# A change to a kernel

A Trainium2 kernel in raw Bass. Each change is traced through the code before it is run; then its result is given, and at the end why.

## The inputs

From the reference program:

~~~python
kernel_name = 'mk_lm_tower_d2_tok_ids256_r4_7c9a2e'
~~~

The reference program's inputs, by name, type and shape:

~~~text
x: int32 [64, 256]
L0_tok_emb_table: float32 [256, 64]
L0_tok_W1: float32 [64, 128]
L0_tok_b1: float32 [64]
L0_tok_W2: float32 [64, 64]
L0_tok_b2: float32 [64]
L0_tok_gamma: float32 [64]
L0_tok_beta: float32 [64]
L0_attn_x_mix: float32 [6, 64]
L0_attn_W_r: float32 [64, 64]
L0_attn_W_k: float32 [64, 64]
L0_attn_W_v: float32 [64, 64]
L0_attn_W_o: float32 [64, 64]
L0_attn_A_w: float32 [64, 64]
L0_attn_B_w: float32 [64, 64]
L0_attn_b_w: float32 [64]
L0_attn_A_a: float32 [64, 64]
L0_attn_B_a: float32 [64, 64]
L0_attn_b_a: float32 [64]
L0_attn_A_g: float32 [64, 128]
L0_attn_B_g: float32 [128, 64]
L0_attn_k_k: float32 [64]
L0_attn_k_a: float32 [64]
L0_attn_r_k: float32 [64]
L0_attn_gn_w: float32 [64]
L0_attn_gn_b: float32 [64]
L0_ffn_gamma: float32 [64]
L0_ffn_beta: float32 [64]
L0_ffn_Wr: float32 [64, 8]
L0_ffn_br: float32 [8]
L0_ffn_W1: float32 [8, 64, 128]
L0_ffn_b1: float32 [8, 128]
L0_ffn_W2: float32 [8, 128, 64]
L0_ffn_b2: float32 [8, 64]
L1_attn_qkv_w: float32 [64, 192]
L1_attn_qkv_b: float32 [192]
L1_attn_proj_w: float32 [64, 64]
L1_attn_proj_b: float32 [64]
L1_ffn_W_gat: float32 [64, 16]
L1_ffn_att_src: float32 [4, 4]
L1_ffn_att_dst: float32 [4, 4]
L1_ffn_b_gat: float32 [16]
L1_ffn_ln_gamma: float32 [16]
L1_ffn_ln_beta: float32 [16]
L1_ffn_W1: float32 [4, 64, 128]
L1_ffn_b1: float32 [4, 128]
L1_ffn_W2: float32 [4, 128, 64]
L1_ffn_b2: float32 [4, 64]
L1_ffn_edge_index: int32 [2, 262144]
~~~

## The kernel

This version passes the check below. Parts that the changes do not touch are left out, as marked.

~~~python
from contextlib import ExitStack
import numpy as np
import concourse.bass as bass
from concourse import mybir
ALU=mybir.AluOpType; ACT=mybir.ActivationFunctionType; AX=mybir.AxisListType
F32=mybir.dt.float32; I32=mybir.dt.int32; U32=mybir.dt.uint32; BF16=mybir.dt.bfloat16
P=128; D=64; M=16384; NT=M//P; EPS=1e-5
HALVES=[(0,slice(0,D)),(1,slice(D,P))]
GI=16
AI=32
T=256; C=64; NC=T//C; LANES=2; ITERS=64//2//LANES
DECAY=-0.6065306597126334
PE_STEPS="xg proj glin zz ss vtok gtk BKt At bon G1 G2 L p2 x2 p4 x4 p8 x8 EE MKV E2 Z0 Z1 W W1T Sp0 O0 U1 Sp1 O1 U2 Sp2 O2 U3 O3 h0 yT wo".split()
ACT_STEPS="xs th za sgt tw ta t1 sq e1 e3 lnk rn V gts BKs Ats bons p2s p4s p8s EEs MKVs E2s Z0s W1Ts S1 S2 S3 Os osq lnv rstd h0s yTs".split()
# ... lines 15 to 21 stand in the diff
CW=64; NCH=RC//CW; NB=3; FPC=2
OOB=float(1<<20)
BIG=1e30
ROW=24
KBIAS=0x20000000
LOC=11; XL=7
NV=2*NT; CA=960; NCA=CA//CW; PA=P*CA; CB=RC-CA
PARTS=((0,64),(64,128))
NORMS=(((0,32),(32,64)),((64,96),(96,128)))
# ... lines 31 to 37 left out
        self.ps=banks; self.pe=pe; self.act=act; self.dve=dve; self.first=first
# ... lines 39 to 49 left out
def sort_plan():
    net=[kind for kind,d,up in network()]+["move"]
    at=0; ready=0.0
    def take(now,most):
        nonlocal at,ready
        n=m=0
        while n<most and at<len(net) and now>=ready:
            now+=2.4; n+=1
            if net[at]=="move": ready=now+20.0; m+=1
            at+=1
        return n,m
# ... lines 61 to 68 left out
def prog(nc, x, embT_d, w1T_d, tb1_d, w2T_d, rows_d, proj_d, wv_d, ag_d, lora_d, bg_d, wo_d, cols_d,
         gam_d, wr_d, br_d, w1_d, b1_d, w2_d, b2_d, qkv_d, proj1_d, wg_d, att_d, lw1_d, lb1_d, lw2_d, lb2_d, fin_d, edges, out):
    with ExitStack() as ctx:
        sb=lambda n,s,d=F32: ctx.enter_context(nc.sbuf_tensor(n,s,d))
        pt=lambda n,s,d=F32: ctx.enter_context(nc.psum_tensor(n,s,d))
        sem=lambda n: ctx.enter_context(nc.semaphore(n))
# ... lines 75 to 78 left out
        H=sb("h_res",[P,NT,D]); ident=sb("ident",[P,P]); ones_f=sb("ones_f",[P,P])
        A0=0; C0=12164; D0=31620; TOTAL=42300; S0=TOTAL-2*RC
        arena=sb("arena",[P,TOTAL])
        def bump(off,end):
            at=[off]
            def take(shape,dt=F32):
                n=int(np.prod(shape)); n=n if dt!=BF16 else (n+1)//2
                v=arena[:,at[0]:at[0]+n]; at[0]+=n
                assert at[0]<=end,(at[0],end)
                if dt!=F32: v=v.bitcast(dt)
                if len(shape)==2: v=v.rearrange("p (a b) -> p a b",b=shape[1])
                if len(shape)==3: v=v.rearrange("p (a b c) -> p a b c",b=shape[1],c=shape[2])
                return v
            take.at=at
            return take
        PS=[pt(f"bank{k}",[P,512]) for k in range(8)]
# ... lines 95 to 115 left out
        s_ld=sem("edges_loaded"); s_const=sem("constants_ready"); s_v=sem("dve_step"); s_key=sem("keys_ready")
        s_sd=sem("sort_block_ready"); s_st=sem("sort_block_stored"); s_sl=sem("sort_block_loaded")
        s_ks=sem("keys_and_pivots_stored"); s_fr=sem("row_edges_loaded"); s_sp=sem("row_steps_ready"); s_sm=sem("row_steps_multiplied"); s_sq=sem("pivots_counted"); s_i2=sem("search_indices_ready"); s_ln=[sem(f"search_rows_gathered_{b}") for b in range(2)]; s_lu=sem("search_rows_used"); s_kr=sem("keys_rearranged"); s_gx=sem("edge_sources_ready")
        s_eps=sem("end_positions_ready"); s_ep=sem("end_positions_stored"); s_epl=sem("start_positions_loaded"); s_zf=sem("zeros_for_terms_ready"); s_zs=sem("terms_zeroed")
        s_gi=sem("scatter_positions_ready"); s_ri=sem("row_indices_ready"); s_ads=sem("dst_terms_scattered"); s_adl=sem("dst_terms_loaded"); s_d0=sem("first_dst_gathered")
        s_gat=[sem(f"gathered_{k}") for k in range(NB)]; s_sum=sem("sums_ready"); s_sst=[sem(f"sums_stored_{k}") for k in range(NB)]
        s_ga=[sem(f"early_gathered_{b}") for b in range(2)]; s_spl=[sem(f"early_spilled_{b}") for b in range(2)]
        s_al=[sem(f"early_loaded_{b}") for b in range(2)]; s_ast=[sem(f"early_sums_stored_{b}") for b in range(2)]; s_am=sem("attn1_constants_set")
        s_xa=sem("exp_arguments_ready"); s_xd=sem("exp_done"); s_ct=sem("carry_ready"); s_cp=sem("carry_transposed"); s_ca=sem("carry_exp_arguments"); s_ce=sem("carry_exp_done")
        s_fg=sem("first_ends_gathered"); s_fw2=sem("first_ends_ready"); s_fs=sem("first_ends_scattered"); s_eg=[sem(f"ends_gathered_{g}") for g in range(NT//32)]
        s_na=sem("node_exp_arguments"); s_ne=sem("node_exp_done")
        TA=PARTS[0][1]
        def spans(*ivs):
            ivs=[list(iv) for iv in ivs]
            def take(shape,dt=F32):
                n=int(np.prod(shape))
                for iv in ivs:
                    if iv[0]+n<=iv[1]:
                        iv[0]+=n
                        return bump(iv[0]-n,iv[0])(shape,dt)
                assert False,(shape,ivs)
# ... lines 137 to 139 left out
        first=bump(AX0,AX0+2*CW*ROW)
# ... lines 141 to 152 left out
        s_tv=sem("table_variance")
# ... lines 154 to 157 left out
        L=[]
        for l in range(LANES):
            B=Lane(PS[4*l:4*l+4],sem(f"pe_step_{l}"),sem(f"act_step_{l}"),sem(f"dve_step_{l}"),1); L.append(B)
            B.ld=sem(f"tokens_loaded_{l}"); B.tk=tks[l]
# ... lines 162 to 171 left out
        s_w=sem("weights_loaded"); s_c=sem("masks_ready");
        s_t=sem("table_matmul"); s_ta=sem("table_act"); s_tt=sem("table_ready"); s_out=sem("out_stored"); s_z=sem("zeros_ready"); s_g=sem("pool_chain")
        col=lambda n: cols[:,COLS.index(n):COLS.index(n)+1]
        STEPS=dict(pe=PE_STEPS,act=ACT_STEPS,dve=DVE_STEPS)
        def mk(eng,me):
            def wait(l,i,*names):
                for e,st,sm in (("pe",PE_STEPS,L[l].pe),("act",ACT_STEPS,L[l].act),("dve",DVE_STEPS,L[l].dve)):
                    at=[st.index(nm.split(":")[1]) for nm in names if nm.split(":")[0]==e]
                    if at: eng.wait_ge(sm,i*len(st)+max(at)+(2 if e=="dve" else 1))
            return wait
        halves=HALVES
        s_mc=sem("layer_masks_and_node_iota_ready")
        con=bump(W0,W2)
# ... lines 185 to 193 stand in the diff
        lst=sb("ln_stat",[P,4,NT])
        s_la=sem("norm_to_act"); s_lb=sem("norm_from_act"); s_lc=sem("norm_log")
        def lanes(pref,n,banks,first=0):
            return [Lane(PS[l*banks:(l+1)*banks],sem(f"{pref}_pe_{l}"),sem(f"{pref}_act_{l}"),sem(f"{pref}_dve_{l}"),first) for l in range(n)]
        big=bump(A0,A0+3072); xTp=[rows_at(A0+3072,(t1-t0)//2,P) for t0,t1 in PARTS]
        take=bump(C0+8192,AX0)
        GC=40; lgs=take([GC,8]); t8=take([GC,8]); q0=take([GC,8]); q1=take([GC,8]); lg2=take([GC,8])
        m1=take([GC]); m2=take([GC]); i1=take([GC]); dd0=take([GC]); w12=take([2,GC]); iom=take([8])
        wfa=take([NT+4,8]); gT=take([5,512])
        FL=[]
        for l in range(2):
            B=Lane(PS[4*l:4*l+4],None,None,None,0); FL.append(B)
            B.hT=big([2,512]); B.acc=take([2,512]); B.tm=(take,big)[l]([2,512])
            B.G=bump(C0+4096*l,C0+4096*l+4096)([2,4,512])
            B.h,B.y,B.bk=(sem(f"ffn0_{n}_{l}") for n in ("hidden","expert_out","turned_back"))
            B.ge,B.mu,B.ad,B.ha=(sem(f"ffn0_{n}_{l}") for n in ("gelu","gated","added","result_added"))
            B.gl=[sem(f"ffn0_gates_loaded_{l}{b}") for b in range(2)]
        s_xn=sem("ffn0_norm_half"); s_xt=sem("ffn0_turned"); s_xs=sem("ffn0_turned_copied"); s_lg=sem("ffn0_logits"); s_gd=sem("ffn0_gate_difference"); s_gt=sem("ffn0_gate_tanh")
        s_gw=sem("ffn0_gates"); s_wt=sem("ffn0_gates_turned"); s_ws=sem("ffn0_gates_copied"); s_gst=[sem(f"ffn0_gates_stored_{c}") for c in range(2)]; NK=NT//8
        AL=lanes("attn1",4,2,first=1); take=bump(C0+8192,AX0)
# ... lines 214 to 222 stand in the diff
            B.xT=take([512]); B.hT=take([2,512]); B.ys=take([2,512])
        s_xst=[sem("xT_stored_0"),sem("xT_stored_1")]; s_tst=[sem("table_stored_0"),sem("table_stored_1")]
        s_xld=[sem("xT_loaded_0"),sem("xT_loaded_1")]; s_yst=[[sem(f"y{q}_stored_{l}") for l in range(2)] for q in range(2)]
        s_fw=sem("layer0_weights_loaded"); s_w2=sem("layer1_weights_loaded")
        def need(eng,B,steps,i,*names,gate=False):
            for e,sm in (("pe",B.pe),("act",B.act),("dve",B.dve)):
                at=[steps[e].index(nm.split(":")[1]) for nm in names if nm.split(":")[0]==e]
                if at: eng.wait_ge(sm,i*len(steps[e])+max(at)+1+(B.first if e=="dve" else 0))
        def ended(eng,L,steps,iters):
            for B in L:
                for e,sm in (("pe",B.pe),("act",B.act),("dve",B.dve)):
                    eng.wait_ge(sm,iters*len(steps[e])+(B.first if e=="dve" else 0))
# ... lines 235 to 246 left out
        s_th=sem("gate_difference_ready"); s_tw=sem("gate_tanh_ready"); s_yl=[sem("y_loaded_0"),sem("y_loaded_1")]; s_yu=sem("y_used"); s_fn=sem("tokens_ready"); s_fv=sem("final_variance"); s_fl=sem("final_log"); s_fr2=sem("final_rstd")
        s_fin=sem("final_rows_loaded")
# ... lines 249 to 253 left out
        x4=xTd.rearrange("(n p) t -> p n t",p=D); y4=yd.rearrange("(n p) (q f) -> p n q f",p=P,q=2)
        @block.sync
        def _(sp):
# ... lines 257 to 265 left out
            sp.dma_start(ad_e.rearrange("(p a b) f -> p a (b f)",p=P,a=16),zfill.unsqueeze(1).broadcast_to((P,16,512))).then_inc(s_zs,16)
            sp.dma_start(tbl.rearrange("(p a b) f -> p a (b f)",p=P,a=8),zfill[:,0:384].unsqueeze(1).broadcast_to((P,8,384))).then_inc(s_zs,16)
            moved=[0]
            def sort_moves(count):
                for _ in range(count):
                    moved[0]+=1; n=moved[0]
                    sp.wait_ge(s_sd,n)
                    if n<=2*XL:
                        k=merge_at((n+1)//2,(n+1)%2)
                        sp.dma_start(sort2,K[k]).then_inc(s_st,16)
                        sp.wait_ge(s_st,16*n)
                        sp.dma_start(K[1-k].rearrange("p (q l) -> p q l",l=16),sortx).then_inc(s_sl,16)
            sort_moves(sum(m for row in REC_AT for _,m in row))
            for l in range(LANES):
                sp.wait_ge(L[l].ld,16*(ITA+1))
                sp.wait_ge(L[l].dve,ITA*len(DVE_STEPS)+1); sp.wait_ge(L[l].pe,ITA*len(PE_STEPS)); sp.wait_ge(L[l].act,ITA*len(ACT_STEPS))
            for dst,src in [(fgam,gam_d),(fwr,wr_d),(fbr,br_d),(fw1,w1_d),(fb1,b1_d),(fw2,w2_d)]:
                sp.dma_start(dst,src).then_inc(s_fw,16)
            with nc.allow_non_contiguous_dma(reason="one bias per partition"):
# ... lines 285 to 291 stand in the diff
            for part,(t0,t1) in enumerate(PARTS):
                k0,k1=t0//8,t1//8; b0,b1=k0//2,k1//2
                if part==0: sort_moves(sum(m for _,m in PRE_AT))
                sp.wait_ge(s_ws,b1)
                for j in range(4): sp.dma_start(gd[j,:,b0:b1,:],gT[32*j:32*j+8,0:b1-b0,:]).then_inc(s_gst[part],16)
                sp.wait_ge(s_xt,k1); sp.wait_ge(s_gst[part],64)
                for k in range(k0,k1):
                    for l,B in enumerate(FL):
                        if k>=2: sp.wait_ge(B.mu,4*(k-1))
                        for h,s in HALVES:
                            sp.dma_start(B.G[s,k%2,:,:],gd[(k%2)*2+l].rearrange("(q a) b t -> a q b t",a=2)[h^l,:,k//2,:].unsqueeze(0).broadcast_to((D,4,512))).then_inc(B.gl[k%2],16)
                    if part==0 and k: sort_moves(sum(m for _,m in FFN_AT[k-1]))
                if part==0:
                    sort_moves(2*XL+1-moved[0])
                    sp.dma_start(keys2,K[0]).then_inc(s_ks,16)
                    sp.dma_start(pvp[1:P,:],pv[0:P-1,:]).then_inc(s_ks,16)
                    sp.dma_start(ep_d[0:1].unsqueeze(0),zrow[:,:]).then_inc(s_ep,16)
                    sp.wait_ge(s_ks,32)
                    with nc.allow_non_contiguous_dma(reason="one word per row"):
                        sp.dma_start(prevk[1:P,0:1],keys_d[0:PA-CA].rearrange("(p c) -> p c",c=CA)[:,CA-1:CA]).then_inc(s_fr,16)
                        sp.dma_start(prevk[:,1:2],keys_d[PA-1:NE-1].rearrange("(p c) -> p c",c=CB)[:,0:1]).then_inc(s_fr,16)
                        sp.dma_start(klast[:,:],keys_d[PA-1:PA].unsqueeze(0).bitcast(I32)).then_inc(s_fr,16)
# ... lines 314 to 327 stand in the diff
                        sp.dma_start(ep_d[1:NV*P+1].rearrange("(t q) -> q t",q=P),endp).then_inc(s_ep,16)
                        sp.wait_ge(s_ep,32)
                        sp.dma_start(startp,ep_d[0:NV*P].rearrange("(t q) -> q t",q=P)).then_inc(s_epl,16)
            def y_load(i):
                for l in range(2):
                    if i: need(sp,YL[l],Y_STEPS,i-1,"pe:h3")
                    sp.dma_start(YL[l].xT[0:D].unsqueeze(1),x4[:,i*2+l:i*2+l+1,:]).then_inc(s_xld[l],16)
# ... lines 335 to 363 left out
            def y_in(i,first):
                for b in range(2):
                    if not first: sp.wait_ge(s_yu,2*i+b-1)
                    sp.dma_start(yb[b],yv[:,bass.ds((i*2+b)*8,8),:]).then_inc(s_yl[b],16)
# ... lines 368 to 371 left out
            sp.dma_start(out.rearrange("(n p) f -> p n f",p=P), H[:,:,:]).then_inc(s_out,16)
            sp.wait_ge(s_out,16)
        @block.gpsimd
        def _(pool):
            G=nc.gpsimd; n=[0]
            def lk(ins):
                n[0]+=1; ins.then_inc(s_g,1); pool.wait_ge(s_g,n[0])
# ... lines 379 to 407 left out
            for r in range(8):
                if r>=2: pool.wait_ge(s_lu,r-1)
                rows=land[r%2].rearrange("p (t w) -> p t w",w=64)
                for u in range(32):
                    t=32*r+u
                    G.indirect_dma_start(out=rows[:,u,:],out_offset=None,in_=keysb,in_offset=bass.IndirectOffsetOnAxis(ap=idx2[:,t:t+1],axis=0)).then_inc(s_ln[r%2],16)
            pool.wait_ge(s_gx,1)
            stored=pool.value_load(glim[0:1,0:1],min_val=16*PARTS[0][1]//8,max_val=16*GI)
            for l in range(2):
                pool.wait_ge(s_tst[l],stored)
# ... lines 418 to 422 left out
            for j in range(NCA):
                if j>=2: pool.wait_ge(s_spl[j%2],16*(j//2))
                for c in range(CW):
                    G.indirect_dma_start(out=early_b[j%2][:,c,:],out_offset=None,in_=tbl,
                        in_offset=bass.IndirectOffsetOnAxis(ap=gidx[:,j*CW+c:j*CW+c+1],axis=0)).then_inc(s_ga[j%2],16)
                    if j and c==CW//4: spill(j-1)
# ... lines 429 to 435 stand in the diff
                            in_=nodeG[:,t,20:24],in_offset=None,bounds_check=NE-1,oob_is_err=False).then_inc(s_ads,16)
            for l in range(2): pool.wait_ge(s_tst[l],16*GI)
            pool.wait_ge(s_ri,1)
            for h in range(2): G.indirect_dma_start(out=dst0[:,h,:],out_offset=None,in_=tbl,in_offset=bass.IndirectOffsetOnAxis(ap=didx[:,h:h+1],axis=0)).then_inc(s_d0,16)
            for j in range(NCH-NCA):
                if j>=NB: pool.wait_ge(s_sst[j%NB],16*(j//NB))
                for c in range(CW):
                    G.indirect_dma_start(out=rch[:,j%NB,c,:],out_offset=None,in_=tbl,
                        in_offset=bass.IndirectOffsetOnAxis(ap=gidx[:,CA+j*CW+c:CA+j*CW+c+1],axis=0)).then_inc(s_gat[j%NB],16)
            for b in range(2): pool.wait_ge(s_ast[b],16*len(range(b,NCA,2)))
            for k in range(NB): pool.wait_ge(s_sst[k],16*len(range(k,NCH-NCA,NB)))
            for h in range(2): G.indirect_dma_start(out=fixr[:,h,:],out_offset=None,in_=sums_d,in_offset=bass.IndirectOffsetOnAxis(ap=fidx[:,h:h+1],axis=0)).then_inc(s_fg,16)
            pool.wait_ge(s_fw2,1)
            for h in range(2): G.indirect_dma_start(out=sums_d,out_offset=bass.IndirectOffsetOnAxis(ap=fidx[:,h:h+1],axis=0),in_=fixr[:,h,:],in_offset=None).then_inc(s_fs,16)
            pool.wait_ge(s_fs,32)
            for t in range(NT):
                for h,at in ((0,ends),(1,ends2)):
                    G.indirect_dma_start(out=at[:,t,:],out_offset=None,in_=sums_d,in_offset=bass.IndirectOffsetOnAxis(ap=eidx[:,h*NT+t:h*NT+t+1],axis=0)).then_inc(s_eg[t//GT],16)
        @block.tensor
        def _(pe):
# ... lines 456 to 466 left out
            def it(i):
                def step(fn):
                    for l in range(LANES):
                        B=L[l]
                        r=fn(l,B,lambda *n: wait(l,i,*n))
                        r.then_inc(B.pe,1)
# ... lines 473 to 508 left out
                def each(o,a,b,l,B):
# ... lines 510 to 555 left out
                def x4(l,B,w):
# ... lines 557 to 647 left out
            for part,(t0,t1) in enumerate(PARTS):
                xn,xTa=xnp[part],xTp[part]; k0,k1=t0//8,t1//8
                if part: recurrence(1)
                half=lambda g: [c for c,(a,b) in enumerate(NORMS[part]) if a<=8*g<b][0]
                def turned(g):
                    pe.wait_ge(s_xn,2*part+half(g)+1)
                    if g>=k0+2: pe.wait_ge(s_xs,g-1)
# ... lines 655 to 667 left out
                pe.wait_ge(s_gw,2*part+2); pe.wait_ge(s_xs,k1)
# ... lines 669 to 676 left out
                def hidden(l,n):
                    B=FL[l]; s=HALVES[l][1]
                    if n>=8*k0+2: pe.wait_ge(B.ge,n-1)
                    mm(B.ps[n%2][:,:],fw1[s,n%8,:],xTa[s,4*(n//8-k0):4*(n//8-k0)+4,:].rearrange("p u t -> p (u t)")).then_inc(B.h,1)
                def expert(l,n):
                    B=FL[l]; e=n%8; k=n//8; q=e//2; m=5*k+(0,1,3,4)[q]
                    if e%2==0:
                        if q<2 and k>k0: pe.wait_ge(B.mu,4*k-1+q)
                        if q==2: pe.wait_ge(B.mu,4*k+2)
                        if q==3: pe.wait_ge(B.ha,k) if k>k0 else pe.wait_ge(B.mu,4*k+1)
                    pe.wait_ge(B.ge,n+1)
                    mm(B.ps[2+m%2][HALVES[(e%2)^l][1],:],fw2[:,e,:],B.hT[:,n%2,:]).then_inc(B.y,1)
                def back(l,k):
                    B=FL[l]; m=5*(k+1)+2
                    pe.wait_ge(B.ad,3*k+3); pe.wait_ge(B.mu,4*k+5 if k+1<k1 else 4*k1)
# ... lines 692 to 702 left out
                for B in FL: pe.wait_ge(B.ha,k1); pe.wait_ge(B.ge,8*k1)
                if part==0:
                    for c in range(32):
                        b=c//2
                        pe.wait_ge(s_sp,c+1)
                        if c%2==0 and b>=8: pe.wait_ge(s_sq,b-7)
                        for u in range(8):
                            k=8*(c%2)+u
                            mm(PS[b%8][:,k*32:(k+1)*32],stp[c%2][:,u*P:(u+1)*P],dph[:,:],True,False)
# ... lines 712 to 718 stand in the diff
                        for B in AL:
                            need(pe,B,A_STEPS,i,*names)
                            fn(B).then_inc(B.pe,1)
                    def xT(B):
                        pe.wait_ge(B.dve,i*len(A_STEPS["dve"])+1)
                        return mm(B.ps[0][0:D,0:P],B.xs,ident[:,:])
                    step(xT,"act:xs")
# ... lines 726 to 737 left out
                    step(PT,"act:ex","dve:sb")
                    def pv(B):
                        for h,s in HALVES:
                            for g in range(4):
                                r=mm(B.ps[0][s,384+g*16:384+(g+1)*16],B.PT[:,g,h*D:(h+1)*D],B.V[:,h,g*16:(g+1)*16])
                        return r
                    step(pv,"act:PTs","dve:vb")
# ... lines 745 to 764 stand in the diff
                    for t in range(4): r=mm(four(B.ps[2+e//2][:,:])[:,t,(e%2)*D:(e%2+1)*D],B.hT[:,e%2,t*P:(t+1)*P],lw2[:,e,:])
                    return r
                for k,e in [("h",0),("h",1),("y",0),("h",2),("y",1),("h",3),("y",2),("y",3)]:
                    for l,B in enumerate(YL):
                        if k=="h":
                            if e==0: pe.wait_ge(s_xld[l],16*i+16)
                            elif l: need(pe,B,Y_STEPS,i,f"act:g{e-1}")
# ... lines 772 to 786 left out
        def _(act):
# ... lines 788 to 800 left out
            def it(i):
                def step(fn,*need):
                    for l in range(LANES):
                        wait(l,i,*need)
                        fn(L[l]).then_inc(L[l].act,1)
                for l in range(LANES):
                    wait(l,i,"dve:oneh")
                    act.dma_start(L[l].tk[:,:],xr[bass.ds((i+1)*LANES+l,1),:].broadcast_to((P,512))).then_inc(L[l].ld,16)
# ... lines 809 to 849 left out
            nl=[0]
            def norm_act(part):
                xn,sq=xnp[part],sqp[part]
                log_and_exp()
                for a,b in NORMS[part]:
                    h=slice(a,b)
                    nl[0]+=1; act.wait_ge(s_la,nl[0])
                    A.activation(sq[:,h,:],xn[:,h,:],ACT.Square).then_inc(s_lb,1)
                    nl[0]+=1; act.wait_ge(s_la,nl[0])
                    A.activation(lst[:,2,h],lst[:,1,h],ACT.Ln,scale=1.0/D,bias=eps[:,0:1]).then_inc(s_lc,1)
                    act.wait_ge(s_lc,nl[0]//2)
                    A.activation(lst[:,3,h],lst[:,2,h],ACT.Exp,scale=-0.5).then_inc(s_lb,1)
            for part,(t0,t1) in enumerate(PARTS):
                xn,xTa=xnp[part],xTp[part]; k0,k1=t0//8,t1//8
# ... lines 864 to 866 left out
                for g in range(k0,k1):
                    act.wait_ge(s_xt,g+1)
                    A.activation(xTa[:,4*(g-k0):4*(g-k0)+4,:].rearrange("p u t -> p (u t)"),PS[g%2][:,:],ACT.Identity,scale=fgam[:,0:1],bias=fgam[:,1:2]).then_inc(s_xs,1)
                for c in range(2):
                    act.wait_ge(s_gd,2*part+c+1)
                    gc=NORMS[part][c][1]-NORMS[part][c][0]
                    A.activation(dd0[:,0:gc],dd0[:,0:gc],ACT.Tanh,scale=0.5).then_inc(s_gt,1)
                for b in range(k0//2,k1//2):
                    act.wait_ge(s_wt,b+1)
                    A.copy(gT[:,b-k0//2,:],PS[(4,5,0,1)[(b-k0//2)%4]][:,:]).then_inc(s_ws,1)
                for n in range(8*k0,8*k1):
                    for B in FL:
                        act.wait_ge(B.h,n+1)
                        if n>=8*k0+2: act.wait_ge(B.y,n-1)
                        A.activation(B.hT[:,n%2,:],B.ps[n%2][:,:],ACT.Gelu,bias=fb1[:,n%8:n%8+1]).then_inc(B.ge,1)
                for B in FL: act.wait_ge(B.ha,k1)
                norm_act(part)
                with act.Fori(t0//4,t1//4) as i:
                    def step(fn,*names):
                        for l,B in enumerate(AL):
                            need(act,B,A_STEPS,i,*names)
                            fn(B,l).then_inc(B.act,1)
                    def xs(B,l):
                        return A.copy(B.xs.unsqueeze(1),xn[:,bass.ds(i*4+l,1),:])
                    step(xs)
                    step(lambda B,l:A.copy(B.xT[0:D],B.ps[0][0:D,0:P]),"pe:xT")
                    def q(B,l):
                        A.copy(B.Q[0:D,0:D],B.ps[0][0:D,P:P+D]); return A.copy(B.Q[D:P,D:P],B.ps[0][D:P,P:P+D])
                    step(q,"pe:qkv")
                    step(lambda B,l:A.activation(B.E,B.E,ACT.Exp,scale=8**-0.5),"dve:sb")
                    step(lambda B,l:A.copy(B.PT.rearrange("p a b -> p (a b)"),B.ps[1][:,:]),"pe:PT")
# ... lines 898 to 921 stand in the diff
                        for B in YL:
                            need(act,B,Y_STEPS,i,f"pe:h{u}")
                            A.activation(B.hT[:,u%2,:],B.ps[u%2][:,:],ACT.Gelu,bias=lb1[:,u:u+1]).then_inc(B.act,1)
                act.wait_ge(s_xa,j+1)
# ... lines 926 to 930 left out
            for g in range(NG):
# ... lines 932 to 934 left out
                A.activation(F.nx,F.nx,ACT.Exp).then_inc(s_ne,1)
                act.wait_ge(s_fv,g+1)
                A.activation(F.st[:,2,:],F.st[:,1,:],ACT.Ln,scale=1.0/16,bias=eps[:,0:1]).then_inc(s_fl,1)
# ... lines 938 to 942 left out
        def _(dve):
            V=nc.vector; n=[0]
            def lk(ins):
                n[0]+=1; ins.then_inc(s_v,1); dve.wait_ge(s_v,n[0])
# ... lines 947 to 961 left out
            V.tensor_scalar(K[0],K[1],sgn[:,0:1],None,ALU.mult).then_inc(s_key,1)
# ... lines 963 to 994 left out
            def norm(dst,k):
                lk(V.tensor_reduce(tst[:,2:4],h0,AX.X,ALU.add))
                lk(V.tensor_scalar(tst[:,2:4],tst[:,2:4],1.0/D,None,ALU.mult))
                lk(V.tensor_tensor(dst,h0,tst[:,2:4].unsqueeze(2).broadcast_to((P,2,D)),ALU.subtract))
                lk(V.tensor_tensor(tm[:,:,:],dst,dst,ALU.mult))
                lk(V.tensor_reduce(tst[:,2:4],tm[:,:,:],AX.X,ALU.add))
                V.tensor_scalar(tst[:,2:4],tst[:,2:4],1.0/D,EPS,ALU.mult,ALU.add).then_inc(s_tv,1)
                dve.wait_ge(s_ta,3+2*k)
                lk(V.tensor_tensor(dst,dst,tst[:,0:2].unsqueeze(2).broadcast_to((P,2,D)),ALU.mult))
# ... lines 1004 to 1015 left out
            def exchange(d,up):
# ... lines 1017 to 1021 left out
                else:
                    x,y=(t.rearrange("p (g u b w d) -> p g u b w d",u=2,b=up//(2*d),w=2,d=d) for t in (x,y))
                    for u in range(2):
                        V.tensor_tensor(y[:,:,u,:,0,:],x[:,:,u,:,0,:],x[:,:,u,:,1,:],ALU.max if u else ALU.min)
                        last=V.tensor_tensor(y[:,:,u,:,1,:],x[:,:,u,:,0,:],x[:,:,u,:,1,:],ALU.min if u else ALU.max)
# ... lines 1027 to 1051 left out
            def it(i):
                def burst(k):
                    if i<ITA: steps_of(REC_AT[i][k])
                def step(fn,*need):
                    for l in range(LANES):
                        wait(l,i,*need)
                        fn(L[l],l).then_inc(L[l].dve,1)
# ... lines 1059 to 1103 left out
            def recurrence(run,each=lambda i: None):
# ... lines 1105 to 1107 left out
                for i in range(i0,i1):
                    it(i); each(i)
                for l in range(LANES):
                    dve.wait_ge(L[l].ld,16*(i1+1))
                    dve.wait_ge(L[l].pe,i1*len(PE_STEPS)); dve.wait_ge(L[l].act,i1*len(ACT_STEPS)); dve.wait_ge(L[l].dve,i1*len(DVE_STEPS)+1)
            recurrence(0)
            lk(V.memset(eps[:,:],EPS))
# ... lines 1115 to 1122 stand in the diff
                    lk(V.tensor_reduce(lst[:,0,h],src[:,h,:],AX.X,ALU.add))
                    V.scalar_tensor_tensor(out=dst[:,h,:],in0=row(0),scalar=-1.0/D,in1=src[:,h,:],op0=ALU.mult,op1=ALU.add).then_inc(s_la,1)
                    nl[0]+=1; nb[0]+=1; dve.wait_ge(s_la,nl[0]); dve.wait_ge(s_lb,nb[0])
                    V.tensor_reduce(lst[:,1,h],sq[:,h,:],AX.X,ALU.add).then_inc(s_la,1)
# ... lines 1127 to 1133 stand in the diff
                dve.wait_ge(s_sm,2*b+2)
                lk(V.tensor_tensor(cnt,v[:,:,1:32],startp[:,ts].unsqueeze(2).broadcast_to((P,16,31)),ALU.is_le))
                lk(V.tensor_reduce(r2[:,ts],cnt,AX.X,ALU.add))
                V.scalar_tensor_tensor(out=r1[:,ts],in0=v[:,:,0],scalar=32.0,in1=r2[:,ts],op0=ALU.mult,op1=ALU.add).then_inc(s_sq,1)
            def pivots():
# ... lines 1139 to 1157 left out
            def keys_apart():
# ... lines 1159 to 1162 left out
                V.tensor_scalar(glim[:,:],glim[:,:],float(16*(GI-PARTS[0][1]//8)),float(16*PARTS[0][1]//8),ALU.mult,ALU.add).then_inc(s_gx,1)
            used=[0]; landed=[0,0]
            def search_round():
                r=used[0]; used[0]+=1; n=32
                landed[r%2]+=16*n; dve.wait_ge(s_ln[r%2],landed[r%2])
                t=n*r; ts=slice(t,t+n); v=land[r%2].rearrange("p (t w) -> p t w",w=64)
                below(t,n,64,v,v,r3)
                lk(V.tensor_scalar(r2[:,ts],r1[:,ts],64.0,None,ALU.mult))
                V.tensor_tensor(endp[:,ts],r2[:,ts],r3[:,ts],ALU.add).then_inc(s_lu,1)
                dve.wait_ge(s_lu,r+1)
                if r==7:
                    lk(V.tensor_scalar(r1[:,:],endp[:,:],-1.0,0.0,ALU.add,ALU.max))
                    V.tensor_copy(eidx[:,:],r1[:,:]).then_inc(s_eps,1)
# ... lines 1176 to 1209 left out
            V.tensor_scalar(iom,iot[:,:],-8.0,None,ALU.add)
            h8=lambda t: t.unsqueeze(2).broadcast_to((P,8,D))
            sc=lambda B: B.ps[1][:,:].rearrange("p (h j) -> p h j",h=8)
            for part,(t0,t1) in enumerate(PARTS):
                xn,xTa=xnp[part],xTp[part]; k0,k1=t0//8,t1//8
# ... lines 1215 to 1221 stand in the diff
                if part==0:
                    V.tensor_copy(i2[0:D],ident[0:D,0:D]); V.tensor_copy(i2[D:P],ident[D:P,D:P])
                    dve.wait_ge(s_fw,16*10)
                for c,(ta,tb) in enumerate(NORMS[part]):
                    gw_=tb-ta; lgs_,t8_,q0_,q1_,lg2_=(t[:,0:gw_,:] for t in (lgs,t8,q0,q1,lg2)); m1_,m2_,i1_,dd_=(t[:,0:gw_] for t in (m1,m2,i1,dd0))
                    g8=lambda t: t.unsqueeze(2).broadcast_to((P,gw_,8)); r8=lambda t: t.unsqueeze(1).broadcast_to((P,gw_,8))
                    dve.wait_ge(s_lg,tb//8)
                    for l in range(2): last=V.tensor_tensor(lgs_.rearrange("p (v l) e -> p v l e",l=2)[:,:,l,:],PS[(2,6)[c]+l][:,0:4*gw_].rearrange("p (t e) -> p t e",e=8),fbr.unsqueeze(1).broadcast_to((P,gw_//2,8)),ALU.add)
# ... lines 1230 to 1238 left out
                    dve.wait_ge(s_gt,2*part+c+1)
# ... lines 1240 to 1249 left out
                for k in range(k0,k1):
                    for q in range(4):
# ... lines 1252 to 1254 left out
                        for l,B in enumerate(FL):
# ... lines 1256 to 1261 left out
                            V.scalar_tensor_tensor(out=B.tm[:,q%2,:] if q else B.acc[:,k%2,:],in0=B.ps[2+m%2][:,:],scalar=fb2[l][:,q:q+1],in1=B.G[:,k%2,q,:],op0=ALU.add,op1=ALU.mult).then_inc(B.mu,1)
                        if q:
                            for l,B in enumerate(FL):
                                dve.wait_ge(B.mu,4*k+q+1)
                                if q>1: dve.wait_ge(B.ad,3*k+q-1)
                                V.tensor_tensor(B.acc[:,k%2,:],B.acc[:,k%2,:],B.tm[:,q%2,:],ALU.add).then_inc(B.ad,1)
                        if part==0: steps_of(FFN_AT[k][q])
                for l in range(2): result(l,k1-1)
                for B in FL: dve.wait_ge(B.ha,k1); dve.wait_ge(B.y,8*k1); dve.wait_ge(B.ge,8*k1)
                if part==0:
                    steps_of((LEFT,0))
                    pivots()
                norm(part,H,xn)
                if part==0: keys_apart()
                if part==0:
# ... lines 1277 to 1285 stand in the diff
                    if part==0: last.then_inc(B.dve,1); dve.wait_ge(B.dve,1)
# ... lines 1287 to 1293 stand in the diff
                            need(dve,B,A_STEPS,i,*names)
                            fn(B,l).then_inc(B.dve,1)
                    step(lambda B,l:V.tensor_tensor(B.K,B.ps[0][:,P+D:2*P].unsqueeze(1).broadcast_to((P,8,D)),h8(hmask),ALU.mult),"act:q")
                    def vb(B,l):
                        v=lambda t: t.rearrange("p (g e d) -> p g e d",g=8,e=2)
                        return V.tensor_tensor(v(B.V.rearrange("p w f -> p (w f)")),v(B.ps[0][:,2*P:3*P]),vmask.unsqueeze(1).unsqueeze(3).broadcast_to((P,8,2,8)),ALU.mult)
                    step(vb,"pe:qkv")
                    step(lambda B,l:V.tensor_reduce(B.mx,sc(B),AX.X,ALU.max),"pe:sc")
                    step(lambda B,l:V.tensor_tensor(B.E,sc(B),h8(B.mx),ALU.subtract),"dve:mx")
                    step(lambda B,l:V.tensor_reduce(B.rs,B.E,AX.X,ALU.add),"act:ex")
                    step(lambda B,l:V.reciprocal(B.rs,B.rs),"dve:sm")
                    step(lambda B,l:V.tensor_tensor(B.o.rearrange("p (h d) -> p h d",h=8),B.ps[0][:,384:448].rearrange("p (h d) -> p h d",h=8),B.rs.unsqueeze(2).broadcast_to((P,8,8)),ALU.mult),"pe:pv","dve:rc")
                    def hh(B,l):
                        v=H[:,bass.ds(i*4+l,1),:]
# ... lines 1308 to 1329 stand in the diff
                V.memset(carry[:,b,0:20],0.0)
                lk(V.memset(carry[:,b,20:24],-BIG))
            for b in range(2): dve.wait_ge(s_spl[b],16*len(range(b,NCA,2)))
            for B in YL: V.memset(B.ys[:,0,0:1],0.0).then_inc(B.dve,1)
            def bias1(i):
                for q in range(2):
                    for l,B in enumerate(YL):
# ... lines 1337 to 1339 left out
                        V.tensor_tensor(v(B.ys[:,q,:]),v(B.ps[2+q][:,:]),b4(lb2[:,2*q:2*q+2,:].rearrange("p a b -> p (a b)")),ALU.add).then_inc(B.dve,1)
            head=lambda f: f//4 if f<16 else f-16
            for n_,(kind,j) in enumerate(STEPS_E):
                for i in FFN1_AT[n_]: bias1(i)
                ea=kind=="early"; c0=j*CW if ea else CA+j*CW; cs=slice(c0,c0+CW)
                R=late_b[j%2] if ea else rch[:,j%NB,:,:]
# ... lines 1346 to 1350 left out
                for f in range(4):
                    last=V.tensor_tensor_scan(adx[:,cs,f],cont[:,cs],adx[:,cs,f],0.0 if j==0 else adx[:,c0-1,f:f+1],ALU.mult,ALU.add)
# ... lines 1353 to 1358 left out
                for f in range(4):
                    last=V.tensor_tensor_scan(mm_[:,1:CW+1,f],neg[:,cs],ee[:,:,f],cin[:,20+f:21+f],ALU.add,ALU.max)
# ... lines 1361 to 1369 left out
                for f in range(20):
                    last=V.tensor_tensor_scan(R[:,:,f],xe[:,0,:,head(f)],R[:,:,f],cin[:,f:f+1],ALU.mult,ALU.add)
# ... lines 1372 to 1374 left out
            for h,cr in enumerate((carry[:,(NCA-1)%2,:],carry[:,2+(NCH-NCA-1)%2,:])):
# ... lines 1376 to 1378 left out
                last=V.tensor_copy(rowx[:,h,2,:],rowk[:,h,6:7].broadcast_to((P,20)))
            last.then_inc(s_ct,1)
# ... lines 1381 to 1403 left out
            for h in range(2):
                for k,t in ((0,fixr[:,h,:]),(1,crow[:,h,0,:])):
                    V.tensor_tensor(f4(t[:,0:16]),f4(t[:,0:16]),w4(h,k),ALU.mult)
                    last=V.tensor_tensor(t[:,16:20],t[:,16:20],fixw[:,h,k,:],ALU.mult)
# ... lines 1408 to 1410 left out
            for g in range(NG):
# ... lines 1412 to 1423 left out
                V.tensor_tensor(F.nx[:,2],esf[:,ts,:],F.den,ALU.subtract).then_inc(s_na,1)
# ... lines 1425 to 1441 left out
                V.tensor_reduce(F.st[:,1,:],F.asq,AX.X,ALU.add).then_inc(s_fv,1)
# ... lines 1443 to 1464 left out
                for u in range(GT//8):
                    k=g*(GT//8)+u; b=k%2
                    dve.wait_ge(s_yl[b],16*(k//2)+16)
                    V.tensor_tensor(ey(yt),ey(yb[b]),F.wf4[:,u*8:u*8+8,:].unsqueeze(3).broadcast_to((P,8,4,D)),ALU.mult).then_inc(s_yu,1)
# ... lines 1469 to 1475 left out
def kernel(**q):
# ... lines 1477 to 1485 left out
    part=lambda p: {n[len(p):]:v for n,v in a.items() if n.startswith(p)}
    tok,g,f,t,m=part('L0_tok_'),part('L0_attn_'),part('L0_ffn_'),part('L1_attn_'),part('L1_ffn_')
    ins=dict(x=_np.concatenate([a['x'],_np.zeros((4,256),a['x'].dtype)]),embT=tok['emb_table'].T,w1T=tok['W1'][:,:64].T,tb1=c(tok['b1']),w2T=tok['W2'].T,
# ... lines 1489 to 1494 left out
        lw1=m['W1'].transpose(1,0,2),lb1=m['b1'].T,lw2=m['W2'].transpose(1,0,2),lb2=rep(m['b2']),
# ... lines 1496 to 1506 left out
~~~

## The check

Each version is built for the chip and then run in the instruction-level simulator with its race detector on. The run must end, and the outputs must be finite and agree with the reference within bounds. A version can fail by a data race, a semaphore race, a deadlock, NaN or inf, wrong values, a read of memory that it has not written, or a refusal by the build. The simulator fills memory that was never written with NaN and refuses most reads of bytes that still belong to an earlier tile.

## Change 1, to the kernel above

~~~diff
--- before.py
+++ after.py
@@ -15,7 +15,6 @@
 DVE_STEPS="oneh sg w cs ssm kn A R b0 B kp K rk g1 g2 l o d1 d2 d4 d8 bv gb gtb gtw Z1 W U1 U2 U3 mu oc var on og yb h".split()
 COLS="b_w b_a k_k k_a r_k mr mw mk mv ma mg b_w2 b_a2 hk_a nk_a".split()
 A_STEPS=dict(pe="xT qkv sc PT pv oT pj".split(), act="xs xTs q ex PTs oTs".split(), dve="kb vb mx sb sm rc on h".split())
-G_STEPS=dict(pe="xT hg".split(), act="xs xTs hgs".split(), dve="ms rs md rd".split())
 Y_STEPS=dict(pe=["h0","h1","y0","h2","y1","h3","y2","y3"], act=[f"g{e}" for e in range(4)], dve=["b0","b1"])
 NE=262144; EC=NE//P
 RC=EC
@@ -185,9 +184,9 @@
         fgam=con([2]); fwr=con([8]); fbr=con([8]); fw1=con([8,P]); fb1=con([8]); fw2=con([8,D]); fb2=[con([4]),con([4])]; i2=con([D])
         con2=bump(W2,PR0)
         aw=con2([3*D]); ap=con2([D]); hmask=con2([8]); vmask=con2([2])
-        gw=con2([16]); gatt=con2([2,16]); lw1=con2([4,P]); lb1=con2([4]); lw2=con2([4,D]); lb2=con2([4,D])
+        gatt=con2([2,16]); lw1=con2([4,P]); lb1=con2([4]); lw2=con2([4,D]); lb2=con2([4,D])
         iot=sb("iota8",[P,8]); iom4=sb("iota_below_four",[P,4]); iot_i=sb("iota8_i",[P,8],I32); mk_i=sb("mask_iota",[P,2],I32); mkf=sb("mask_iota_f",[P,2])
-        eps=sb("eps",[P,1])
+        eps=sb("eps",[P,1]); gw=sb("graph_weights",[P,ROW])
         rows_at=lambda at,n,w: arena[:,at:at+n*w].rearrange("p (a b) -> p a b",b=w)
         xnp=[rows_at(C0-t0*D,NT,D) for t0,t1 in PARTS]
         sqp=[rows_at(C0+8192-t0*D,NT,D) for t0,t1 in PARTS]
@@ -214,9 +213,8 @@
         for B in AL:
             B.xs=take([D]); B.xT=take([P]); B.Q=take([P]); B.K=take([8,D]); B.V=take([2,D]); B.E=take([8,D])
             B.PT=take([4,P]); B.mx=take([8]); B.rs=take([8]); B.o=take([D]); B.oT=take([P])
-        GL=lanes("gat",2,4,first=1); take=bump(C0+8192,AX0)
-        for B in GL:
-            B.xs=take([4,D]); B.xT=take([512]); B.tm=take([4,16])
+        gxT=bump(C0+12864,AX0)([max(t1-t0 for t0,t1 in PARTS)//4,2*P])
+        s_gn=sem("node_norm_half"); s_gt=sem("node_turned"); s_gx=sem("node_turned_copied"); s_gh=sem("node_products"); s_gr=sem("node_rows_copied")
         xe=PS[5][:,:].rearrange("p (k c f) -> p k c f",k=2,f=4)
         YL=lanes("ffn1",2,4,first=1); YL[1].ps=[PS[4],PS[4],PS[6],PS[7]]; take=bump(E0+NT*ROW,W2)
         for B in YL:
@@ -285,7 +283,7 @@
                 for l in range(2):
                     for h,s in HALVES: sp.dma_start(fb2[l][s],b2_d.rearrange("(q a) d -> a d q",a=2)[h^l]).then_inc(s_fw,16)
             sp.wait_ge(s_zs,32)
-            for dst,src in [(aw[0:D+1],qkv_d),(ap[0:D+1],proj1_d),(gw[0:D],wg_d),(gatt,att_d),(lw1[0:D],lw1_d),(lb1,lb1_d),(lw2,lw2_d),(lb2,lb2_d)]:
+            for dst,src in [(aw[0:D+1],qkv_d),(ap[0:D+1],proj1_d),(gw[0:D,0:16],wg_d),(gw[D:P,0:16],wg_d),(gatt,att_d),(lw1[0:D],lw1_d),(lb1,lb1_d),(lw2,lw2_d),(lb2,lb2_d)]:
                 sp.dma_start(dst,src).then_inc(s_w2,16)
             x4=xTd.rearrange("(n p) t -> p n t",p=D)
             t4=tbl.rearrange("(n p) f -> p n f",p=P)
@@ -314,14 +312,14 @@
                     for c0,c1,p0,n in SPANS:
                         sp.dma_start(K[1][:,c0:c1],keys_d[p0:p0+P*n].rearrange("(p c) -> p c",p=P)).then_inc(s_kr,16)
                 for B in FL: sp.wait_ge(B.ha,k1); sp.wait_ge(B.gl[0],16*k1); sp.wait_ge(B.gl[1],16*k1)
-                with sp.Fori(k0,k1) as i:
-                    for l in range(2):
-                        need(sp,GL[l],G_STEPS,i,"act:xTs")
-                        sp.dma_start(x4[:,bass.ds(i*2+l,1),:],GL[l].xT[0:D].unsqueeze(1)).then_inc(s_xst[l],16)
-                        need(sp,GL[l],G_STEPS,i,"dve:rd")
-                        sp.dma_start(t4[:,bass.ds((i*2+l)*4,4),:],nodeG[:,bass.ds((i*2+l)*4,4),:]).then_inc(s_tst[l],16)
-                ended(sp,GL,G_STEPS,k1)
-                for l in range(2): sp.wait_ge(s_xst[l],16*k1); sp.wait_ge(s_tst[l],16*k1)
+                for b in range(t0//4,t1//4):
+                    sp.wait_ge(s_gr,b+1)
+                    sp.dma_start(t4[:,4*b:4*b+4,:],nodeG[:,4*b:4*b+4,:]).then_inc(s_tst[b%2],16)
+                sp.wait_ge(s_gx,t1//4)
+                for b in range(t0//4,t1//4):
+                    for h,s in HALVES:
+                        sp.dma_start(x4[:,b,:].rearrange("d (u a p) -> d u a p",u=2,a=2)[:,:,h,:],gxT[s,b-t0//4,:].rearrange("d (u p) -> d u p",u=2)).then_inc(s_xst[b%2],16)
+                for l in range(2): sp.wait_ge(s_xst[l],32*k1); sp.wait_ge(s_tst[l],16*k1)
                 if part==0:
                     sp.wait_ge(s_eps,1)
                     with nc.allow_non_contiguous_dma(reason="node order"):
@@ -429,7 +427,7 @@
             spill(NCA-1)
             pool.wait_ge(s_gi,1); pool.wait_ge(s_zs,32)
             for t0,t1 in PARTS:
-                ended(pool,GL,G_STEPS,t1//8)
+                pool.wait_ge(s_gr,t1//4)
                 for h in range(2):
                     for t in range(t0,t1):
                         G.indirect_dma_start(out=ad_e,out_offset=bass.IndirectOffsetOnAxis(ap=sidx[:,h*NT+t:h*NT+t+1],axis=0),
@@ -712,7 +710,7 @@
                             r=mm(PS[b%8][:,k*32:(k+1)*32],stp[c%2][:,u*P:(u+1)*P],dpl[:,:],False,True)
                         r.then_inc(s_sm,1)
                     pe.wait_ge(s_sq,16)
-                    pe.wait_ge(s_w2,16*8)
+                    pe.wait_ge(s_w2,16*9)
                 pe.wait_ge(s_am,part+1)
                 with pe.Fori(t0//4,t1//4) as i:
                     def step(fn,*names):
@@ -745,20 +743,22 @@
                     step(lambda B: mm(B.ps[0][0:D,0:P],B.o,ident[:,:]),"dve:on")
                     step(lambda B: mm(B.ps[0][:,448:512],B.oT[0:D+1],ap[0:D+1]),"act:oTs")
                 ended(pe,AL,A_STEPS,t1//4)
-                with pe.Fori(k0,k1) as i:
-                    def step(fn,*names):
-                        for B in GL:
-                            need(pe,B,G_STEPS,i,*names)
-                            fn(B).then_inc(B.pe,1)
-                    def xT(B):
-                        for t in range(4): r=mm(B.ps[0][0:D,t*P:(t+1)*P],B.xs[:,t,:],ident[:,:])
-                        return r
-                    step(xT,"act:xs")
-                    def hg(B):
-                        for t in range(4): r=mm(B.ps[1][:,t*16:(t+1)*16],B.xT[0:D,t*P:(t+1)*P],gw[0:D])
-                        return r
-                    step(hg,"act:xTs")
-                ended(pe,GL,G_STEPS,k1)
+                g0,g1=t0//4,t1//4
+                for b in range(g0,g1+1):
+                    if b<g1:
+                        pe.wait_ge(s_gn,2*part+[c for c,(a,z) in enumerate(NORMS[part]) if a<=4*b<z][0]+1)
+                        if b>=g0+4: pe.wait_ge(s_gx,b-3)
+                        for u in range(2): r=nc.tensor.transpose(PS[b%4][:,u*P:(u+1)*P],xn[:,4*b+2*u:4*b+2*u+2,:].rearrange("p a d -> p (a d)"),ident[:,:])
+                        r.then_inc(s_gt,1)
+                    if b>g0:
+                        c=b-1
+                        pe.wait_ge(s_gx,c+1)
+                        if c>=g0+2: pe.wait_ge(s_gr,c-1)
+                        for t in range(4):
+                            s=HALVES[t%2][1]
+                            r=mm(PS[4+2*(c%2)+t%2][:,(t//2)*ROW:(t//2+1)*ROW],gxT[s,c-g0,(t//2)*P:(t//2+1)*P],gw[s,:])
+                        r.then_inc(s_gh,1)
+                pe.wait_ge(s_gx,g1); pe.wait_ge(s_gr,g1)
             with pe.Fori(0,GI) as i:
                 def h(e,B): return mm(B.ps[e%2][:,:],lw1[0:D,e,:],B.xT[0:D])
                 def y(e,B):
@@ -898,24 +898,10 @@
                     step(lambda B,l:A.copy(B.oT[0:D],B.ps[0][0:D,0:P]),"pe:oT")
                 ended(act,AL,A_STEPS,t1//4)
                 norm_act(part)
-                def gat(i,first):
-                    def step(fn,*names):
-                        for l,B in enumerate(GL):
-                            need(act,B,G_STEPS,i,*names)
-                            fn(B,l).then_inc(B.act,1)
-                    step(lambda B,l:A.copy(B.xs,xn[:,bass.ds((i*2+l)*4,4),:]))
-                    def xTs(B,l):
-                        if not first: act.wait_ge(s_xst[l],16*i)
-                        return A.copy(B.xT[0:D],B.ps[0][0:D,:])
-                    step(xTs,"pe:xT")
-                    def hgs(B,l):
-                        return A.copy(nodeG[:,bass.ds((i*2+l)*4,4),0:16],B.ps[1][:,0:D].rearrange("p (t f) -> p t f",t=4))
-                    step(hgs,"pe:hg")
-                if part==0: gat(0,True)
-                with act.Fori(k0 or 1,k1) as i:
-                    gat(i,False)
-                ended(act,GL,G_STEPS,k1)
-                for l in range(2): act.wait_ge(s_xst[l],16*k1)
+                for b in range(t0//4,t1//4):
+                    act.wait_ge(s_gt,b+1)
+                    A.copy(gxT[:,b-t0//4,:],PS[b%4][:,0:2*P]).then_inc(s_gx,1)
+                for l in range(2): act.wait_ge(s_xst[l],32*k1)
             for j in range(NCH):
                 for i in FFN1_AT[j]:
                     for u in range(4):
@@ -1115,8 +1101,8 @@
             dve.wait_ge(s_mc,1)
             lk(V.tensor_copy(iot[:,:],iot_i[:,:]))
             lk(V.tensor_scalar(iom4[:,:],iot[:,0:4],-8.0,None,ALU.add))
-            nl=[0]; nb=[0]; nx=[0]
-            def norm(part,src,dst,each=None):
+            nl=[0]; nb=[0]; nx=[0]; ng=[0]
+            def norm(part,src,dst,each=None,seen=None):
                 sq=sqp[part]
                 for a,b in NORMS[part]:
                     h=slice(a,b); row=lambda k: lst[:,k,h].unsqueeze(2).broadcast_to((P,b-a,D))
@@ -1127,7 +1113,7 @@
                     nl[0]+=1; nb[0]+=1; dve.wait_ge(s_lb,nb[0])
                     last=V.tensor_tensor(dst[:,h,:],dst[:,h,:],row(3),ALU.mult)
                     if each is None: lk(last)
-                    else: last.then_inc(each,1); nx[0]+=1; dve.wait_ge(each,nx[0])
+                    else: last.then_inc(each,1); seen[0]+=1; dve.wait_ge(each,seen[0])
             b4=lambda t: t.unsqueeze(1).broadcast_to((P,4)+tuple(t.shape[1:]))
             def pivots_counted(b):
                 ts=slice(16*b,16*b+16); v=PS[b%8][:,:].rearrange("p (t k) -> p t k",k=32)
@@ -1215,7 +1201,7 @@
                 if part: recurrence(1,scatter_positions)
                 norm(part,H,xn)
                 if part==0: steps_of(PRE_AT[0])
-                norm(part,xn,xn,s_xn)
+                norm(part,xn,xn,s_xn,nx)
                 if part==0: steps_of(PRE_AT[1])
                 V.tensor_scalar(iom,iot[:,:],-8.0,None,ALU.add)
                 V.memset(wfa[:,t0:t1+4,:],0.0)
@@ -1277,9 +1263,12 @@
                     lk(V.tensor_scalar(mk_i[:,1:2],mk_i[:,0:1],63,3,ALU.bitwise_and,ALU.logical_shift_right))
                     lk(V.tensor_scalar(mk_i[:,0:1],mk_i[:,0:1],6,None,ALU.logical_shift_right))
                     lk(V.tensor_copy(mkf[:,:],mk_i[:,:]))
-                    dve.wait_ge(s_w2,16*8)
+                    dve.wait_ge(s_w2,16*9)
                     V.tensor_scalar(hmask,iot[:,:],mkf[:,1:2],None,ALU.is_equal)
                     V.tensor_scalar(vmask,iot[:,0:2],mkf[:,0:1],None,ALU.is_equal)
+                    for k in range(2):
+                        lk(V.tensor_tensor(AL[0].K[:,0,0:16],gw[:,0:16],gatt[:,k,:],ALU.mult))
+                        lk(V.tensor_reduce(gw[:,16+4*k:20+4*k],AL[0].K[:,0,0:16].rearrange("p (g e) -> p g e",g=4),AX.X,ALU.add))
                 for B in AL:
                     V.memset(B.xT[D:D+1],1.0); V.memset(B.oT[D:D+1],1.0)
                     V.memset(B.Q[0:D,D:P],0.0); last=V.memset(B.Q[D:P,0:D],0.0)
@@ -1287,7 +1276,7 @@
                 V.memset(eps[:,:],EPS).then_inc(s_am,1)
                 dve.wait_ge(s_am,part+1)
                 for i in range(t0//4,t1//4):
-                    if part==0 and i in (4,6,9,11,13,15): search_round()
+                    if part==0 and i in (2,4,6,8,10,12,14): search_round()
                     if part: row_edges(i-t0//4)
                     def step(fn,*names):
                         for l,B in enumerate(AL):
@@ -1308,22 +1297,15 @@
                         return V.tensor_tensor(v,v,B.ps[0][:,448:512].unsqueeze(1),ALU.add)
                     step(hh,"pe:pj")
                 ended(dve,AL,A_STEPS,t1//4)
+                norm(part,H,xn,s_gn,ng)
                 if part==0:
                     while used[0]<8: search_round()
-                norm(part,H,xn)
-                if part==0:
-                    for B in GL: V.memset(B.tm,0.0).then_inc(B.dve,1)
-                with dve.Fori(k0,k1) as i:
-                    def step(fn,*names):
-                        for l,B in enumerate(GL):
-                            need(dve,B,G_STEPS,i,*names)
-                            if not names[1:]: dve.wait_ge(B.dve,i*len(G_STEPS["dve"])+1)
-                            fn(B,l).then_inc(B.dve,1)
-                    for k,(m,r_) in enumerate((("hgs","ms"),("hgs","md"))):
-                        step(lambda B,l:V.tensor_tensor(B.tm,nodeG[:,bass.ds((i*2+l)*4,4),0:16],b4(gatt[:,k,:]),ALU.mult),"act:hgs",*(["dve:rs"] if k else []))
-                        step(lambda B,l:V.tensor_reduce(nodeG[:,bass.ds((i*2+l)*4,4),16+4*k:20+4*k],B.tm.rearrange("p t (g e) -> p t g e",g=4),AX.X,ALU.add),f"dve:{r_}")
-                ended(dve,GL,G_STEPS,k1)
-                for l in range(2): dve.wait_ge(s_xst[l],16*k1)
+                for b in range(t0//4,t1//4):
+                    dve.wait_ge(s_gh,b+1)
+                    for a in range(2): last=V.tensor_copy(nodeG[:,4*b:4*b+4,:].rearrange("p (u a) f -> p u a f",a=2)[:,:,a,:],PS[4+2*(b%2)+a][:,0:2*ROW].rearrange("p (u f) -> p u f",u=2))
+                    last.then_inc(s_gr,1)
+                dve.wait_ge(s_gr,t1//4)
+                for l in range(2): dve.wait_ge(s_xst[l],32*k1)
             lk(V.tensor_tensor(esf,nodeG[:,:,16:20],nodeG[:,:,20:24],ALU.add))
             lk(V.scalar_tensor_tensor(out=esf,in0=esf,scalar=0.2,in1=esf,op0=ALU.mult,op1=ALU.max))
             for b in (1,3):
~~~

### Trace

1. The diff, in order.
- G_STEPS is deleted.
- `gw` leaves con2 and becomes its own [P,24] tensor, about 96 bytes per partition.
- The GL lanes go. `gxT` is a [16,256] view at C0+12864, and five semaphores are bound: `s_gn`, `s_gt`, `s_gx`, `s_gh`, `s_gr`.
- Sync loads `wg_d` into both halves of `gw` (nine s_w2 loads) and stores tables and xT per block of four node tiles, counting 16 on s_tst and 32 on s_xst.
- Pool waits on s_gr before the dst scatters.
- PE waits s_w2 at 144, transposes into banks 0-3 and multiplies into banks 4-7.
- ACT copies banks 0-3 to gxT and waits s_xst at 32*k1.
- DVE gets a `seen` counter in norm, folds the attention vectors into gw[:,16:24], moves search rounds, and copies banks 4-7 to nodeG.

2. Weights. Eight sources become nine with the second `wg_d` load, and 16*9=144 is waited by both PE and DVE. Columns 0:16 of both halves are loaded by DMA. Columns 16:24 are written by two `lk` reductions from AL[0].K, whose 16 scratch columns are written under `lk` just before. PE waits `s_am` before attention, and DVE increments it later in program order, so gw is whole before PE reads it.

3. gxT space. One AL lane takes 64+128+128+512+128+512+512+8+8+64+128=2192 words, and four lanes end at C0+8192+8768=C0+16960. gxT takes 16*256=4096 words from C0+12864 and ends at the same C0+16960, a span the passing code already fits below AX0. It covers lanes 2 and 3, whose contents are mostly old attention data, so an early read would mostly find stale finite bytes.

4. Counts on the xT and table stores. Part 0 has b=0..15, so each parity has 8 blocks: s_xst is 8*32=256=32*k1 with k1=8, and s_tst is 128=16*k1. Part 1 ends at 32*16 and 16*16. These agree.

5. Do the new semaphore names collide? Earlier, in the same function: `s_kr=sem("keys_rearranged"); s_gx=sem("edge_sources_ready")`, and in the ffn0 line `s_gt=sem("ffn0_gate_tanh")`. The new line, which stands after both, is `s_gt=sem("node_turned"); s_gx=sem("node_turned_copied")`. The engine bodies follow it, so every use of either name there takes the later object. `s_gn`, `s_gh` and `s_gr` have no other binding in the printed lines.

6. Users of s_gx after the rebinding. In keys_apart DVE issues `V.tensor_scalar(glim[:,:],...).then_inc(s_gx,1)`, reached in part 0 right after the ffn0 norm and before attention. Pool has `pool.wait_ge(s_gx,1)`. ACT adds one per gxT copy. So when part 0 reaches the node step, s_gx already stands at 1, and after ACT's copy b it stands at b+2.

7. PE, first trips of part 0. At b=0, s_gn reaches 1 and PE transposes into PS[0]. At b=1 it transposes into PS[1], then takes c=0: `pe.wait_ge(s_gx,c+1)` asks for 1, which keys_apart already gave. PE then reads `gxT[s,0,...]` as stationary operand, while ACT's `A.copy(gxT[:,0,:],PS[0][:,0:2*P])` may not have run. ACT first goes through both halves of `norm_act`, whereas s_gn=1 comes after the first half only, so PE plausibly arrives first. Does another wait order that copy before the matmul? s_gn comes from DVE's norm and covers only ACT's norm operations; s_gr is not yet waited on. Nothing does.

8. A middle trip. At b=4, `pe.wait_ge(s_gx,b-3)` asks for 1, which is already there, so PE may rewrite PS[0] while ACT still has to copy block 0 from it. c=3 asks for 4, which ACT reaches with its third copy, b=2, so PE reads gxT block 3 ahead of ACT's write. The lag is one at every trip of part 0. At the end `sp.wait_ge(s_gx,16)` is met with fifteen copies, so the last xT store can read gxT block 15 before it is written.

9. Users of s_gt. ACT's `A.activation(dd0...,ACT.Tanh,...).then_inc(s_gt,1)` runs twice in part 0, so s_gt is 2 before the node step. Then `act.wait_ge(s_gt,b+1)` asks 1 and 2 for b=0 and b=1, both met by ACT's own Tanhs. Those copies need no transpose at all. Block 2 asks for 3, PE's first transpose. So ACT reads PS[b%4] two blocks ahead of PE's ordering, on the same bank and quadrants. The Trainium skill's PSUM page says two engines on one bank and quadrant at once are a collision that the hardware does not arbitrate, so the guard must be a semaphore.

10. Part 1 gates: s_gt is 18 after part 0, while DVE asks `dve.wait_ge(s_gt,2*part+c+1)`, that is 3 and 4. DVE can read dd0 before the Tanh has written it. This is a second, later unordered pair.

11. Could this show as a hang or as a semaphore race instead? Extra counts only make waits pass sooner, so no wait starves. Increments from two engines meet on each name. DVE's keys_apart increment precedes ACT's copies through the s_la chain, and ACT's Tanhs precede PE's transposes through the norm chain. Each wait thus meets a determinate set of increments, in the node step merely the wrong one. What remains unordered is the memory.

12. Remaining places. PE writes even t from rows 0-63 and odd t from rows 64-127 into different banks (4/5, or 6/7), so two row tiles never share one. `s_gr` at c-1 guards bank reuse at distance two. DVE's copies take 4-byte elements from one PSUM input each and wait on s_gh, which has one producer. The seven search rounds in attention plus the closing while loop make eight. These close.

13. Weighing: the two rebound names leave PE's reads of gxT against ACT's writes, and ACT's reads of banks 0-3 against PE's transposes, without order on every schedule in part 0. Stale values would follow, but the race detector should meet the unordered accesses first. The forecast is a data race in the part 0 node step.

Verdict before the run: it fails with a data race (chance of passing: 3 in 100).

### Result

The version failed with a data race.

~~~text
PsumBankConflict: PSUM bank conflict (core 0): Activation READ(bank0) and the earlier PE WRITE(bank0) both use PSUM bank 0, partitions 0-31, and nothing orders them: the earlier instruction is PE instruction #6981 and engine Activation is only synchronized with PE instructions through #6979.
Prior Instruction I-16076 :  PE Matmult out=[dt.float32@bank0_set+128:[[512, 128], [1, 128]]] in=[dt.float32@ident_set:[[128, 128], [1, 128]], dt.float32@arena_set+12292:[[42300, 128], [1, 128]]] start_tensor_calc=True stop_tensor_calc=True is_transpose=True tile_size=(128, 128) tile_position=(0, 0)  update:S[node_turned]++1
Current Instruction I-23443 : ACT TensorCopy wait:S[node_turned]>=1 out=[dt.float32@arena_set+25028:[[42300, 128], [1, 256]]] in=[dt.float32@bank0_set:[[512, 128], [1, 256]]]  update:S[node_turned_copied]++1
~~~

## Trying a fix

Steps 5 and 9 found this: ACT's `node_turned>=1` is met by its own Tanh increment, so its bank0 read is unordered against PE instruction #6981. The same slip sits on `s_gx` (steps 6 to 8). Both node semaphores need names of their own at every use.

~~~diff
--- before.py
+++ after.py
@@ -215,5 +215,5 @@
             B.PT=take([4,P]); B.mx=take([8]); B.rs=take([8]); B.o=take([D]); B.oT=take([P])
         gxT=bump(C0+12864,AX0)([max(t1-t0 for t0,t1 in PARTS)//4,2*P])
-        s_gn=sem("node_norm_half"); s_gt=sem("node_turned"); s_gx=sem("node_turned_copied"); s_gh=sem("node_products"); s_gr=sem("node_rows_copied")
+        s_gn=sem("node_norm_half"); s_nturn=sem("node_turned"); s_ncopy=sem("node_turned_copied"); s_gh=sem("node_products"); s_gr=sem("node_rows_copied")
         xe=PS[5][:,:].rearrange("p (k c f) -> p k c f",k=2,f=4)
         YL=lanes("ffn1",2,4,first=1); YL[1].ps=[PS[4],PS[4],PS[6],PS[7]]; take=bump(E0+NT*ROW,W2)
@@ -316,5 +316,5 @@
                     sp.wait_ge(s_gr,b+1)
                     sp.dma_start(t4[:,4*b:4*b+4,:],nodeG[:,4*b:4*b+4,:]).then_inc(s_tst[b%2],16)
-                sp.wait_ge(s_gx,t1//4)
+                sp.wait_ge(s_ncopy,t1//4)
                 for b in range(t0//4,t1//4):
                     for h,s in HALVES:
@@ -748,10 +748,10 @@
                     if b<g1:
                         pe.wait_ge(s_gn,2*part+[c for c,(a,z) in enumerate(NORMS[part]) if a<=4*b<z][0]+1)
-                        if b>=g0+4: pe.wait_ge(s_gx,b-3)
+                        if b>=g0+4: pe.wait_ge(s_ncopy,b-3)
                         for u in range(2): r=nc.tensor.transpose(PS[b%4][:,u*P:(u+1)*P],xn[:,4*b+2*u:4*b+2*u+2,:].rearrange("p a d -> p (a d)"),ident[:,:])
-                        r.then_inc(s_gt,1)
+                        r.then_inc(s_nturn,1)
                     if b>g0:
                         c=b-1
-                        pe.wait_ge(s_gx,c+1)
+                        pe.wait_ge(s_ncopy,c+1)
                         if c>=g0+2: pe.wait_ge(s_gr,c-1)
                         for t in range(4):
@@ -759,5 +759,5 @@
                             r=mm(PS[4+2*(c%2)+t%2][:,(t//2)*ROW:(t//2+1)*ROW],gxT[s,c-g0,(t//2)*P:(t//2+1)*P],gw[s,:])
                         r.then_inc(s_gh,1)
-                pe.wait_ge(s_gx,g1); pe.wait_ge(s_gr,g1)
+                pe.wait_ge(s_ncopy,g1); pe.wait_ge(s_gr,g1)
             with pe.Fori(0,GI) as i:
                 def h(e,B): return mm(B.ps[e%2][:,:],lw1[0:D,e,:],B.xT[0:D])
@@ -900,6 +900,6 @@
                 norm_act(part)
                 for b in range(t0//4,t1//4):
-                    act.wait_ge(s_gt,b+1)
-                    A.copy(gxT[:,b-t0//4,:],PS[b%4][:,0:2*P]).then_inc(s_gx,1)
+                    act.wait_ge(s_nturn,b+1)
+                    A.copy(gxT[:,b-t0//4,:],PS[b%4][:,0:2*P]).then_inc(s_ncopy,1)
                 for l in range(2): act.wait_ge(s_xst[l],32*k1)
             for j in range(NCH):
~~~

With separate names, `node_turned` counts only PE's transposes and `node_turned_copied` only ACT's copies, so each wait for b+1, c+1 or b-3 covers the access it guards. The Tanh and edge-source counts return to their own semaphores. The number of semaphores and the space stay the same. The remaining risk is a fault hidden behind this one, such as an overlap with left-out buffers or a later unordered access; the printed counts close, so a pass is more likely. Chance of passing: 80 in 100.

The patched version passed the check.

The run confirms that giving the two node semaphores names of their own cures the fault, and that no further fault shows in the simulator; the patched version was not run on a chip. The patch adds no wait and gives up no part of the change. The failing run named only the `node_turned` pair, so the `s_gx` half of the rename is not proven on its own; by the code it is needed too.

## Why change 1 failed

The deciding rule is the code's: a wait orders only what its count stands for, and a Python name stands for the object bound last when the engine bodies use it. Before the change, `need` waited on each GL lane's own pe and act semaphores, which no Tanh or edge-source step raised.

A chip could be harmed too (not run): the Trainium skill's PSUM page says that two engines on one bank and quadrant at once raise PSUM_COLLISION and that readers mostly get wrong data. Without overlap, ACT may still copy the bank's old contents.

The trace in hindsight. Step 9 decided it, resting on the rebinding found in step 5: it named ACT reading banks 0-3 on Tanh counts.

Step 8 is false in "PE may rewrite PS[0] while ACT still has to copy block 0 from it". Before b=4, PE has passed c=2, whose `pe.wait_ge(s_gx,c+1)` asks 3; with one count from keys_apart that needs two ACT copies, blocks 0 and 1, so block 0 is already copied. Two slips do not touch the verdict. In step 6 the norm before keys_apart is the attention norm, `norm(part,H,xn)` after the ffn0 loop. In step 3 gxT starts 288 words into lane 2, which begins at C0+12576, so it does not cover all of that lane.

The early gxT reads of step 7 and the dd0 gate of step 10 (18 against 3 and 4) are not named by the message. The patched version has neither, because each purpose has its own semaphore. The dd0 reader itself likely stands on left-out lines.

To carry over. When a change binds new semaphore names in a long function, search the whole function for earlier bindings of the same names: the later one silently merges the counts, and a wait can then be met by another step's increments.
